# A change to a kernel

A Trainium2 kernel in raw Bass for eight cores. Each change is traced through the code before it is run; then its result is given, and at the end why.

## The inputs

From the reference program:

~~~python
kernel_name = 'mk_prb_d1_jaxref_1024_b3e958'
def setup_inputs(seed: int = 0):
    np.random.seed(seed)
    _w = jnp.asarray
    def _L0_attn_setup():
        import jax, jax.numpy as jnp
        import numpy as np
        EMBED_DIM = 1024
        NUM_HEADS = 16
        HEAD_DIM = EMBED_DIM // NUM_HEADS
        key = jax.random.key(seed)
        k1, k2, k3 = jax.random.split(key, 3)
        B, S, E = (2, 2048, EMBED_DIM)
        x = jax.random.normal(k1, (B, S, E), dtype=jnp.float32)
        w_qkv = jax.random.normal(k2, (3 * E, E), dtype=jnp.float32) * (1.0 / np.sqrt(E))
        w_out = jax.random.normal(k3, (E, E), dtype=jnp.float32) * (1.0 / np.sqrt(E))
        return {'x': x, 'w_qkv': w_qkv, 'w_out': w_out}
    _L0_attn_in = _L0_attn_setup()
    def _L0_ffn_setup():
        import jax, jax.numpy as jnp
        import numpy as np
        B, S, D, H, E, K = (4, 2048, 1024, 4096, 4, 2)
        key = jax.random.key(seed)
        ks = jax.random.split(key, 7)
        s1 = 1.0 / np.sqrt(D)
        s2 = 1.0 / np.sqrt(H)
        return {'x': jax.random.normal(ks[0], (B, S, D), jnp.float32), 'w1': jax.random.uniform(ks[1], (E, D, H), jnp.float32, -s1, s1), 'b1': jax.random.uniform(ks[2], (E, H), jnp.float32, -s1, s1), 'w2': jax.random.uniform(ks[3], (E, H, D), jnp.float32, -s2, s2), 'b2': jax.random.uniform(ks[4], (E, D), jnp.float32, -s2, s2), 'wr': jax.random.uniform(ks[5], (D, E), jnp.float32, -s1, s1), 'br': jax.random.uniform(ks[6], (E,), jnp.float32, -s1, s1)}
    _L0_ffn_in = _L0_ffn_setup()
    _d = {
        "L0_attn_x": _L0_attn_in["x"],
        "L0_attn_w_qkv": _L0_attn_in["w_qkv"],
        "L0_attn_w_out": _L0_attn_in["w_out"],
        "L0_ffn_w1": _L0_ffn_in["w1"],
        "L0_ffn_b1": _L0_ffn_in["b1"],
        "L0_ffn_w2": _L0_ffn_in["w2"],
        "L0_ffn_b2": _L0_ffn_in["b2"],
        "L0_ffn_wr": _L0_ffn_in["wr"],
        "L0_ffn_br": _L0_ffn_in["br"],
    }
    _x0 = _d["L0_attn_x"]
    _d["L0_attn_x"] = jax.random.normal(jax.random.fold_in(jax.random.key(seed), 1), (8, 2048, 1024), dtype=_x0.dtype)
    del _x0
    return _d
~~~

## The kernel

This version passes the check below. Parts that the changes do not touch are left out, as marked.

~~~python
import contextlib
import numpy as np
import concourse.bass as bass
import concourse.mybir as mybir
from concourse.bass_utils import run_bass_kernel_spmd
F32 = mybir.dt.float32
BF16 = mybir.dt.bfloat16
I32 = mybir.dt.int32
AF = mybir.ActivationFunctionType
ALU = mybir.AluOpType
AX = mybir.AxisListType
S = 2048
D = 1024
NE = 4
HID = 4096
NTS = 16
NDC = 8
NPAIR = 8
CAP = 1152
ENGINES = ("sync", "gpsimd", "tensor", "vector", "scalar")
class _Plan:
    def __init__(self):
        self.blocks = [{e: [] for e in ENGINES}]
        self.conds = {}
    def brk(self, cond=None):
        self.blocks.append({e: [] for e in ENGINES})
        if cond is not None:
            self.conds[len(self.blocks) - 1] = cond
    def emit(self, eng, fn):
        self.blocks[-1][eng].append(fn)
    def run(self, nc):
# ... lines 32 to 35 left out
            def body(e, ops):
                if cond is None:
                    for f in ops:
                        f(e)
                else:
                    with e.If(cond(e)):
                        for f in ops:
                            f(e)
# ... lines 44 to 49 left out
def build_nc():
    nc = bass.Bass("TRN2", target_bir_lowering=False)
    x_h = nc.dram_tensor("x", [S, D], F32, kind="ExternalInput")
    wqk_h = nc.dram_tensor("wqk", [NPAIR, 128, 2048], F32, kind="ExternalInput")
    wv_h = nc.dram_tensor("wv", [2, 128, 4096], F32, kind="ExternalInput")
    wo_h = nc.dram_tensor("wo", [128, 8192], F32, kind="ExternalInput")
    w1_h = nc.dram_tensor("w1", [NE, D, HID], F32, kind="ExternalInput")
    b1_h = nc.dram_tensor("b1", [NE, HID], F32, kind="ExternalInput")
    w2_h = nc.dram_tensor("w2", [NE, HID, D], F32, kind="ExternalInput")
    b2_h = nc.dram_tensor("b2", [NE, D], F32, kind="ExternalInput")
    wr_h = nc.dram_tensor("wrt", [NE, D], F32, kind="ExternalInput")
    br_h = nc.dram_tensor("br", [NE], F32, kind="ExternalInput")
    y_h = nc.dram_tensor("y", [S, D], F32, kind="ExternalOutput")
    xn_h = nc.dram_tensor("xn_tm", [S, D], BF16, kind="Internal")
    base = (nc.sbuf_base + 31) // 32 * 32
    def at(name, shape, dt, off):
        return nc.alloc_sbuf_tensor_at(name, shape, dt, offset=base + off)
    top = [0]
    def small(name, shape, dt=F32):
        size = 2 if dt == BF16 else 4
        for s in shape[1:]:
            size *= s
        t = at(name, shape, dt, top[0])
        top[0] += (size + 31) // 32 * 32
        return t
# ... lines 75 to 85 left out
    c0125 = small("c0125", [128, 1])
    cneg1 = small("cneg1", [128, 1])
    cm05 = small("cm05", [128, 1])
    br_bc = small("br_bc", [128, 4])
# ... lines 90 to 125 left out
    g2b = small("g2b", [128, 64], BF16)
    g3b = small("g3b", [128, 64], BF16)
    idx_sb = small("idx_sb", [128, 64], I32)
    gate_sb = small("gate_sb", [128, 64])
    SMALL = 14080
    assert top[0] <= SMALL, top[0]
    o_xn, o_v, o_g, o_qk = SMALL, SMALL + 32768, SMALL + 65536, SMALL + 81920
    o_p = o_qk + 16384
    o_cat = o_p + 24576
    o_wv = o_cat + 32768
    o_wp = o_wv + 16384
    o_xg = o_wp + 8192
    xn_fm = at("xn_fm", [128, NDC * S], BF16, o_xn)
    v_sb = at("v_sb", [128, NTS * NPAIR * 192], BF16, o_v)
    q_sb = [at(f"q{i}", [128, S], BF16, o_qk + 8192 * i) for i in range(2)]
    k_sb = [at(f"k{i}", [128, S], BF16, o_qk + 4096 + 8192 * i) for i in range(2)]
    p_sb = [at(f"p{i}", [128, 1024], BF16, o_p + 2048 * i) for i in range(3)]
    rcp = at("rcp", [128, 512], F32, o_p + 6144)
    coefT = at("coefT", [128, S], BF16, o_p + 20480)
    cat = at("cat", [128, NPAIR * S], BF16, o_cat)
    wv = [at(f"wv{i}", [128, 4096], BF16, o_wv + 8192 * i) for i in range(2)]
    wo = at("wo_sb", [128, 8192], BF16, o_wv)
    wp = [at(f"wp{i}", [128, 2048], BF16, o_wp + 4096 * i) for i in range(2)]
    wr_bc = at("wr_bc", [128, 4096], F32, o_xg)
    junk = at("junk", [128, 1024], BF16, o_xg + 16384)
    ohB = at("ohB", [128, 64 * 80], BF16, o_xg)
    ohA = [at(f"ohA{i}", [128, 2048], BF16, o_xg + 10240 + 4096 * i) for i in range(2)]
    xt_off = [o_wv + 8192 + 4096 * t for t in range(2)] + [o_p + 4096 * t for t in range(6)] + \
        [o_cat + 4096 * t for t in range(8)]
    xt = [at(f"xt{t}", [128, 2048], F32, xt_off[t]) if t % 2 == 0 else None for t in range(NTS)]
    xr = [at(f"xr{i}", [128, 1024], F32, o) for i, o in
          enumerate((o_wp, o_wp + 4096, o_p + 16384))]
    w1b = [at(f"w1b{i}", [128, 4096], BF16, o_xn + 8192 * i) for i in range(4)]
    h_sb = at("h_sb", [128, 16 * CAP], BF16, o_v)
    gacc = at("gacc", [128, 1024], F32, o_v + 36864)
    c8 = at("c8", [8, 1024], F32, o_p + 16384)
    cst = at("cst", [128, 1024], BF16, o_wp + 6144)
    dst4 = [at(f"dst{i}", [128, 1024], F32, o_cat + 36864 + 4096 * i) for i in range(4)]
    gw = at("gw", [128, 4096], BF16, o_v + 40960)
    w2b = [at(f"w2b{i}", [128, 4096], BF16, o_qk + 8192 * i) for i in range(4)]
    yacc = at("yacc", [128, 9 * 1024], F32, o_cat)
    xg = at("xg", [128, 8 * CAP], BF16, o_xg)
    xstA = [at(f"xstA{i}", [128, 1024], BF16, o_p + 8192 + 2048 * i) for i in range(4)]
    xstB = [at(f"xstB{i}", [128, 1024], BF16, o_cat + 36864 + 2048 * i) for i in range(9)]
    assert o_xg + 18432 <= nc.sbuf_top - base, (o_xg + 18432, nc.sbuf_top - base)
    def xtile(ts):
        return xt[ts - ts % 2][:, (ts % 2) * 1024:(ts % 2 + 1) * 1024]
    P01 = nc.alloc_psum_tensor("P01", [128, 1024], F32)
    P23 = nc.alloc_psum_tensor("P23", [128, 1024], F32)
    P45 = nc.alloc_psum_tensor("P45", [128, 1024], F32)
    P67 = nc.alloc_psum_tensor("P67", [128, 1024], F32)
    SB = [P01, P23]
    FB = [P67[:, 0:512], P67[:, 512:1024]]
    ctx = contextlib.ExitStack()
    names = ["SX", "SWR", "SWO", "SXN", "SB2", "ST", "SV", "SS", "SG", "SXT", "SGW"]
    for pre, n in (("SXD", 8), ("SWV", 2), ("SWQ", 2), ("SXR", 3), ("SY", 3), ("SA", 2),
                   ("SGA", 9), ("SWA", 4), ("SWB", 4), ("SCD", 4)):
        names += [f"{pre}{i}" for i in range(n)]
    sem = {n: ctx.enter_context(nc.semaphore(n)) for n in names}
    C = {n: 0 for n in sem}
    P = _Plan()
    def W(eng, s, v):
        if v > 0:
            P.emit(eng, lambda e, s=s, v=v: e.wait_ge(sem[s], v))
    def I(eng, s, fn, n=1):
        if n >= 16 and C[s] > 0:
            W(eng, s, C[s])
        C[s] += n
        v = C[s]
        P.emit(eng, lambda e, fn=fn, s=s, n=n: fn(e).then_inc(sem[s], n))
        return v
    def E(eng, fn):
        P.emit(eng, fn)
    def VD(fn):
        E("vector", fn)
        E("vector", lambda v: v.drain())
    for j in range(8):
        I("sync", f"SXD{j}", lambda e, j=j: e.dma_start(
            xt[2 * j][:].rearrange("p (t d) -> p t d", d=1024),
            x_h.ap()[j * 256:(j + 1) * 256, :].rearrange("(t p) d -> p t d", p=128)), 16)
        if j == 0:
            v_b1 = I("sync", "SX", lambda e: e.dma_start(
                b1st[:].rearrange("r (k c) -> r k c", k=4),
                b1_h.ap().rearrange("k (r c) -> r k c", r=32)), 16)
            v_wr = I("sync", "SX", lambda e: e.dma_start(
                wr_bc[0:1, :], wr_h.ap().rearrange("(a k) d -> a (k d)", a=1)), 16)
            v_br = I("sync", "SWR", lambda e: e.dma_start(
                br_bc[:], bass.AP(br_h, 0, [[0, 128], [1, 4]])), 16)
    v_wq = {}
    def load_wqk(hp):
        v_wq[hp] = I("gpsimd", f"SWQ{hp % 2}", lambda g: g.dma_start(wp[hp % 2][:], wqk_h.ap()[hp]), 16)
    def load_wv(i):
        I("gpsimd", f"SWV{i}", lambda g: g.dma_start(wv[i][:], wv_h.ap()[i]), 16)
    def _consts1(g):
        g.memset(ident[:], 1.0)
# ... lines 221 to 281 left out
    guard = [("SS", v_wb[6]), ("SS", v_wb[7])]
# ... lines 283 to 291 left out
    def group(key, pre, mms, evict):
# ... lines 293 to 306 left out
        return gen()
    def qk_group(hp, tt, isq, eng="vector"):
        w = wp[hp % 2]
        dst = (q_sb if isq else k_sb)[hp % 2]
        o = 0 if isq else 128
        def pre():
            return [(f"SWQ{hp % 2}", v_wq[hp])] + [xn_ev[ts] for ts in range(tt * 4, tt * 4 + 4)]
# ... lines 314 to 317 left out
        def evict(bank, v):
            W("vector", "ST", v)
            e = I("vector", "SV", lambda d: d.tensor_copy(dst[:, tt * 512:(tt + 1) * 512], bank))
            (q_ev if isq else k_ev)[(hp, tt)] = ("SV", e)
            return ("SV", e)
        return group(("q" if isq else "k", hp, tt), pre, mms, evict)
    def v_group(half, ts, on_act):
        def pre():
            return [(f"SWV{half}", 16), xn_ev[ts]]
# ... lines 327 to 330 left out
        def evict(bank, v):
            dst = bass.AP(v_sb, (ts * NPAIR + half * 4) * 192,
                          [[NTS * NPAIR * 192, 128], [192, 4], [128, 2], [1, 64]])
            src = bank.rearrange("p (g h c) -> p g h c", g=4, h=2)
            if on_act:
                W("scalar", "ST", v)
                r = ("SS", I("scalar", "SS", lambda s: s.activation(dst, src, AF.Identity)))
            else:
                W("vector", "ST", v)
                r = ("SV", I("vector", "SV", lambda d: d.tensor_copy(dst, src)))
            v_ev[(half, ts)] = r
            return r
        return group(("v", half, ts), pre, mms, evict)
    def run_all(g):
        for _ in g:
            pass
    def logit(ts, k, half):
        if (ts, k, half) == (0, 0, 0):
            W("vector", "SS", v_wb[7])
            W("vector", "SWR", C["SWR"])
            W("vector", "SG", v_c2)
        if half == 0:
            E("vector", lambda v: v.drain())
        E("vector", lambda v: v.scalar_tensor_tensor(
            junk[:, half * 512:(half + 1) * 512], xtile(ts)[:, half * 512:(half + 1) * 512], mv[:, 2 * ts:2 * ts + 1],
            wr_bc[:, k * 1024 + half * 512:k * 1024 + (half + 1) * 512],
            ALU.subtract, ALU.mult,
            accum_out=lraw[:, half * 64 + ts * 4 + k:half * 64 + ts * 4 + k + 1]))
    xnb = [at(f"xnb{i}", [128, 1024], BF16, o_qk + 8192 + 2048 * i) for i in range(4)]
    def norm_stats(j):
        W("vector", f"SXD{j}", 16)
        for ts in (2 * j, 2 * j + 1):
# ... lines 363 to 368 left out
        for ts in (2 * j, 2 * j + 1):
# ... lines 370 to 372 left out
        sl = slice(2 * j, 2 * j + 2)
        E("vector", lambda v: v.drain())
        v_ng = I("vector", "SV", lambda v: v.tensor_scalar_mul(nmr_a[:, sl], mv3[:, sl, 0], -1.0))
        W("scalar", "SV", v_mv)
        E("scalar", lambda s: s.activation(std_a[:, sl], mv3[:, sl, 1], AF.Ln, bias=ceps[:, 0:1]))
        E("scalar", lambda s: s.drain())
        v_r = I("scalar", "SS", lambda s: s.activation(
            r_a[:, sl], std_a[:, sl], AF.Exp, scale=cm05[:, 0:1]))
        W("gpsimd", "SS", v_r)
        W("gpsimd", "SV", v_ng)
        return I("gpsimd", "SG", lambda g: g.tensor_tensor(
            nmr_a[:, sl], nmr_a[:, sl], r_a[:, sl], ALU.mult))
    def norm_rows(ts, v_nm):
        W("scalar", "SG", v_nm)
        if ts >= 4:
            W("scalar", "ST", v_tr[ts - 4])
            W("scalar", "SXN", 16 * (ts - 3))
        v_xn[ts] = I("scalar", "SS", lambda s: s.activation(
            xnb[ts % 4][:], xtile(ts), AF.Identity, bias=nmr_a[:, ts:ts + 1], scale=r_a[:, ts:ts + 1]))
        W("sync", "SS", v_xn[ts])
        if ts >= 1:
            W("sync", "SXN", C["SXN"])
        C["SXN"] += 16
        E("sync", lambda e: e.dma_start(
            xn_h.ap()[ts * 128:(ts + 1) * 128, :], xnb[ts % 4][:]).then_inc(sem["SXN"], 16))
    def transpose_in(ts):
        tb = SB[ts % 2]
        W("tensor", "SS", v_xn[ts])
        W("tensor", *trg[ts % 2])
        for dc in range(NDC):
            fn = (lambda t, dc=dc: t.matmul(
                tb[:, dc * 128:(dc + 1) * 128], xnb[ts % 4][:, dc * 128:(dc + 1) * 128],
                identb[:], start=True, stop=True))
            if dc < NDC - 1:
                E("tensor", fn)
            else:
                v_tr[ts] = I("tensor", "ST", fn)
    def transpose_out(ts):
        eng = "vector" if ts % 2 == 0 else "scalar"
        W(eng, "ST", v_tr[ts])
        dst = bass.AP(xn_fm, ts * 128, [[NDC * S, 128], [S, NDC], [1, 128]])
        src = SB[ts % 2][:].rearrange("p (c t) -> p c t", t=128)
        if ts % 2 == 0:
            xn_ev[ts] = ("SV", I("vector", "SV", lambda v: v.tensor_copy(dst, src)))
        else:
            xn_ev[ts] = ("SS", I("scalar", "SS", lambda s: s.activation(dst, src, AF.Identity)))
        trg[ts % 2] = xn_ev[ts]
    first_logits = [(ts, k, half) for ts in (0, 1, 2, 3, 8) for k in range(NE) for half in range(2)]
    for j in range(10):
# ... lines 422 to 433 left out
                run_all(v_group(0, ts, True))
            if j % 2 == 1:
                run_all(qk_group(0, (j - 3) // 2, False))
                run_all(qk_group(0, (j - 3) // 2, True))
        if j < 8:
            transpose_in(2 * j)
            transpose_in(2 * j + 1)
        for _ in range((0, 0, 4, 5, 5, 5, 5, 5, 5, 6)[j]):
            logit(*first_logits.pop(0))
        if j == 5:
            E("vector", lambda v: v.drain())
            v_t01 = I("vector", "SV", lambda v: v.memset(cnt[:, 0:1], 0.0))
            W("gpsimd", "SV", v_t01)
            load_wv(1)
    steps = [(hp, qt, kb) for hp in range(NPAIR) for qt in range(4) for kb in range(4 * qt + 4)]
    n_st = len(steps)
    v_qk, v_exp, v_msk, v_av = {}, {}, {}, {}
    v_mult = {}
    last_mult = [("SV", C["SV"])]
    W("scalar", "SV", C["SV"])
    W("scalar", "SG", v_c2)
    W("tensor", "SG", v_c2)
    W("vector", "SG", v_c2)
    W("vector", "SXN", C["SXN"])
    def geom(i):
        hp, qt, kb = steps[i]
        jd = max(kb - 4 * qt, 0)
        return hp, qt, kb, 128 * jd, 512 - 128 * jd
    def need(key):
        while key not in done:
            fill(1)
    def emit_qk(i):
        hp, qt, kb, qo, n = geom(i)
        need(("k", hp, kb // 4))
        need(("q", hp, qt))
        sb = SB[i % 2]
        if i >= 2:
            W("tensor", "SS", v_exp[i - 2])
        else:
            W("tensor", *trg[i % 2])
        if kb % 4 == 0:
            W("tensor", *k_ev[(hp, kb // 4)])
        if kb == 0:
            W("tensor", *q_ev[(hp, qt)])
        for h in range(2):
            fn = (lambda t, h=h: t.matmul(
                sb[:, h * 512:h * 512 + n],
                k_sb[hp % 2][h * 64:h * 64 + 64, kb * 128:(kb + 1) * 128],
                q_sb[hp % 2][h * 64:h * 64 + 64, qt * 512 + qo:(qt + 1) * 512],
                start=True, stop=True))
            if h == 0:
                E("tensor", fn)
            else:
                v_qk[i] = I("tensor", "ST", fn)
    def emit_exp(i):
        hp, qt, kb, qo, n = geom(i)
        W("scalar", "ST", v_qk[i])
        if i >= 3:
            W("scalar", "ST", v_av[i - 3])
        src = SB[i % 2][:].rearrange("p (h c) -> p h c", h=2)[:, :, 0:n]
        dst = p_sb[i % 3][:].rearrange("p (h c) -> p h c", h=2)[:, :, 0:n]
        v_exp[i] = I("scalar", "SS", lambda s: s.activation(
            dst, src, AF.Exp, bias=cneg8[:, 0:1], scale=c0125[:, 0:1]))
        if kb >= 4 * qt:
            W("vector", "SS", v_exp[i])
            d = p_sb[i % 3][:].rearrange("p (h c) -> p h c", h=2)[:, :, 0:128]
            m = bass.AP(tri_bf, 0, [[128, 128], [0, 2], [1, 128]])
            v_msk[i] = I("vector", "SV", lambda v: v.tensor_tensor(d, d, m, ALU.mult))
    def emit_av(i):
        hp, qt, kb, qo, n = geom(i)
        if i in v_msk:
            W("tensor", "SV", v_msk[i])
        else:
            W("tensor", "SS", v_exp[i])
        half = hp // 4
        need(("v", half, kb))
        W("tensor", *v_ev[(half, kb)])
        if kb == 0:
            W("tensor", *last_mult[0])
        st, sp = kb == 0, kb == 4 * qt + 3
        p = p_sb[i % 3]
        o = (kb * NPAIR + hp) * 192
        for h in range(2):
            fn = (lambda t, h=h: t.matmul(
                P45[:, h * 512 + qo:(h + 1) * 512], v_sb[:, o + h * 64:o + h * 64 + 128],
                p[:, h * 512:h * 512 + n], start=st, stop=sp))
            if h == 0:
                E("tensor", fn)
            else:
                v_av[i] = I("tensor", "ST", fn)
        if sp:
            W("scalar", "ST", v_av[i])
            W("scalar", *last_mult[0])
            E("scalar", lambda s: s.activation(rcp[0:64, :], P45[64:128, 0:512], AF.Ln))
            v_ln = I("scalar", "SS", lambda s: s.activation(rcp[64:128, :], P45[0:64, 512:1024], AF.Ln))
            W("scalar", "SS", v_ln)
            v_rx = I("scalar", "SS", lambda s: s.activation(rcp[:], rcp[:], AF.Exp, scale=cneg1[:, 0:1]))
            W("vector", "SS", v_rx)
            if dveq:
                E("vector", lambda v: v.drain())
            v_m = 0
            for h in range(2):
                r = slice(h * 64, h * 64 + 64)
                v_m = I("vector", "SV", lambda v, r=r, h=h: v.tensor_tensor(
                    cat[r, hp * S + qt * 512:hp * S + (qt + 1) * 512],
                    P45[r, h * 512:(h + 1) * 512], rcp[r, :], ALU.mult))
            v_mult[(hp, qt)] = v_m
            last_mult[0] = ("SV", v_m)
    fq = []
    popped = [0]
    def fill(n):
        while n > 0 and fq:
            try:
                next(fq[0])
                popped[0] += 1
                n -= 1
            except StopIteration:
                fq.pop(0)
        assert n <= 0 or not fq
    dveq = []
    for ts in (9, 10, 11, 12, 13, 14, 15, 4, 5, 6, 7):
        for k in range(NE):
            for half in range(2):
                dveq.append(lambda ts=ts, k=k, half=half: logit(ts, k, half))
    lgt3 = lgt[:].rearrange("p (t k) -> p t k", k=4)
    rt = {}
    def r_logits():
        E("vector", lambda v: v.drain())
        VD(lambda v: v.tensor_tensor(lgt[:], lraw[:, 0:64], lraw[:, 64:128], ALU.add))
        VD(lambda v: v.tensor_tensor(lgt3, lgt3, bass.AP(r_a, 0, [[16, 128], [1, 16], [0, 4]]), ALU.mult))
        VD(lambda v: v.tensor_tensor(lgt3, lgt3, bass.AP(br_bc, 0, [[4, 128], [0, 16], [1, 4]]), ALU.add))
    def r_max():
        VD(lambda v: v.tensor_reduce(m1a[:], lgt3, AX.X, ALU.max))
        v_d = I("vector", "SV", lambda v: v.tensor_tensor(
            g2a[:].rearrange("p (t k) -> p t k", k=4), lgt3,
            bass.AP(m1a, 0, [[16, 128], [1, 16], [0, 4]]), ALU.subtract))
        W("scalar", "SV", v_d)
        rt["ex"] = I("scalar", "SS", lambda s: s.activation(exa[:], g2a[:], AF.Exp))
    l_e = bass.AP(lgt, 0, [[64, 128], [4, 16], [1, 4], [0, 4]])
    l_j = bass.AP(lgt, 0, [[64, 128], [4, 16], [0, 4], [1, 4]])
    cmpa4 = cmpa[:].rearrange("p (t e j) -> p t e j", e=4, j=4)
    cmpb4 = cmpb[:].rearrange("p (t e j) -> p t e j", e=4, j=4)
    def r_cmp():
        E("vector", lambda v: v.tensor_tensor(cmpa4, l_j, l_e, ALU.is_gt))
        VD(lambda v: v.tensor_tensor(cmpb4, l_j, l_e, ALU.is_equal))
        VD(lambda v: v.tensor_tensor(cmpb4, cmpb4, bass.AP(lowt, 0, [[16, 128], [0, 16], [4, 4], [1, 4]]),
                                     ALU.mult))
        VD(lambda v: v.tensor_tensor(cmpa[:], cmpa[:], cmpb[:], ALU.add))
    def r_mask():
        VD(lambda v: v.tensor_reduce(cnt[:], cmpa[:].rearrange("p (q j) -> p q j", j=4), AX.X, ALU.add))
        VD(lambda v: v.tensor_single_scalar(mask2[:], cnt[:], 1.5, ALU.is_le))
    def r_gate():
        W("vector", "SS", rt["ex"])
        VD(lambda v: v.tensor_tensor(g2a[:], exa[:], mask2[:], ALU.mult))
        VD(lambda v: v.tensor_reduce(Sa[:], g2a[:].rearrange("p (t k) -> p t k", k=4), AX.X, ALU.add))
        VD(lambda v: v.reciprocal(rSa[:], Sa[:]))
    def r_gate2():
        VD(lambda v: v.tensor_tensor(
            agate[:].rearrange("p (t k) -> p t k", k=4), g2a[:].rearrange("p (t k) -> p t k", k=4),
            bass.AP(rSa, 0, [[16, 128], [1, 16], [0, 4]]), ALU.mult))
        coef3 = coef[:].rearrange("p (t k) -> p t k", k=8)
        E("vector", lambda v: v.memset(coef3[:, :, 4:8], 1.0))
        E("vector", lambda v: v.memset(coefT[:], 0.0))
        rt["coef"] = I("vector", "SV", lambda v: v.tensor_scalar(
            coef3[:, :, 0:4], agate[:].rearrange("p (t k) -> p t k", k=4), -1.0, 1.0, ALU.mult, ALU.add))
        fq.insert(1 if fq else 0, rank_group())
    def rank_group():
        def gen():
            bank_i[0] += bank_i[0] % 2
            bank_i[0] += 2
            W("tensor", *guard[0])
            W("tensor", *guard[1])
            W("tensor", "SV", rt["coef"])
            E("tensor", lambda t: t.matmul(FB[0][:, 0:64], tri[:], mask2[:], start=True, stop=True))
# ... lines 608 to 610 left out
            v_e = I("vector", "SV", lambda v: v.tensor_copy(totf[:], FB[1][:, 0:64]))
            guard[0] = guard[1] = ("SV", v_e)
            dveq[0:0] = [r_cum, r_slot, r_pos, r_hot, r_split] + [(lambda c=c: r_val(c)) for c in range(5)] + \
                [(lambda e_=e_, k=k: r_low(e_, k)) for e_ in range(NE) for k in range(4)]
            yield
        return gen()
    def r_cum():
        E("vector", lambda v: v.drain())
        E("vector", lambda v: v.tensor_copy(tid_f[:], tid_i[:]))
        VD(lambda v: v.tensor_copy(cumA[:], totf[:]))
        bufs = [cumA, cumB]
        for lev in range(4):
            d = 4 << lev
            src, dst = bufs[lev % 2], bufs[(lev + 1) % 2]
            E("vector", lambda v, src=src, dst=dst, d=d: v.tensor_copy(dst[:, 0:d], src[:, 0:d]))
            VD(lambda v, src=src, dst=dst, d=d: v.tensor_tensor(
                dst[:, d:64], src[:, d:64], src[:, 0:64 - d], ALU.add))
# ... lines 628 to 642 left out
    def r_pos():
        VD(lambda v: v.tensor_copy(posi[:], posf[:]))
        VD(lambda v: v.tensor_single_scalar(posi[:], posi[:], 7, ALU.arith_shift_right))
        VD(lambda v: v.tensor_copy(hib[:], posi[:]))
        VD(lambda v: v.scalar_tensor_tensor(lob[:], hib[:], -128.0, posf[:], ALU.mult, ALU.add))
        for tt in range(4):
            fq.insert(1 if fq else 0, coef_group(tt))
    def r_hot():
        W("vector", "SG", v_c2)
        VD(lambda v: v.tensor_tensor(
            hot[:].rearrange("p (q t) -> p q t", t=16), bass.AP(hib, 0, [[64, 128], [1, 64], [0, 16]]),
            bass.AP(iotb, 0, [[128, 128], [0, 64], [1, 16]]), ALU.is_equal))
    def r_split():
        VD(lambda v: v.tensor_copy(g1b[:], agate[:]))
        VD(lambda v: v.tensor_tensor(cumA[:], agate[:], g1b[:], ALU.subtract))
        VD(lambda v: v.tensor_copy(g2b[:], cumA[:]))
        VD(lambda v: v.tensor_tensor(cumB[:], cumA[:], g2b[:], ALU.subtract))
        VD(lambda v: v.tensor_copy(g3b[:], cumB[:]))
    def r_val(c):
# ... lines 662 to 665 left out
        elif c == 1:
            E("vector", lambda v: v.tensor_tensor(
                bass.AP(ohB, c * 16, [[5120, 128], [320, 16], [80, 4], [1, 16]]),
                hot[:].rearrange("p (s e t) -> p s e t", e=4, t=16),
                bass.AP(iotb, 0, [[128, 128], [1, 16], [0, 4], [0, 16]]), ALU.mult))
        else:
            g = (g1b, g2b, g3b)[c - 2]
            E("vector", lambda v: v.tensor_tensor(
                dst, src, bass.AP(g, 0, [[64, 128], [1, 64], [0, 16]]), ALU.mult))
    v_oh = {}
    def r_low(e_, k):
        if k == 0:
            E("vector", lambda v: v.drain())
            if e_ >= 2:
                need(("oh", e_ - 2))
                W("vector", "ST", v_oh[e_ - 2])
        rt[("low", e_)] = I("vector", "SV", lambda v: v.tensor_tensor(
            ohA[e_ % 2][:, k * 512:(k + 1) * 512].rearrange("p (s m) -> p s m", m=128),
            bass.AP(iotb, 0, [[128, 128], [0, 4], [1, 128]]),
            bass.AP(lob, k * 16 + e_, [[64, 128], [4, 4], [0, 128]]), ALU.is_equal))
        if k == 3:
            fq.insert(1 if fq else 0, oh_group(e_))
    def oh_group(e_):
        def pre():
            return [("SV", rt[("low", e_)])]
# ... lines 691 to 694 left out
        def evict(bank, v):
            v_oh[e_] = v
            W("vector", "ST", v)
            E("vector", lambda d: d.drain())
            VD(lambda d: d.tensor_copy(cmpa[:, 0:80], bank[:, 0:80]))
            E("vector", lambda d: d.scalar_tensor_tensor(
                cmpa[:, 80:96], cmpa[:, 16:32], 128.0, cmpa[:, 0:16], ALU.mult, ALU.add))
            VD(lambda d: d.tensor_tensor(cmpa[:, 96:112], cmpa[:, 32:48], cmpa[:, 48:64], ALU.add))
            E("vector", lambda d: d.tensor_copy(idx_sb[:, e_ * 16:(e_ + 1) * 16], cmpa[:, 80:96]))
            rt["idx"] = I("vector", "SV", lambda d: d.tensor_tensor(
                gate_sb[:, e_ * 16:(e_ + 1) * 16], cmpa[:, 96:112], cmpa[:, 64:80], ALU.add))
            return ("SV", rt["idx"])
        return group(("oh", e_), pre, mms, evict)
    def coef_group(tt):
        def gen():
            b = bank_i[0] % 2
            bank_i[0] += 1
            W("tensor", *guard[b])
            W("tensor", "SV", rt["coef"])
            v_t = 0
            for k in range(4):
                ts = tt * 4 + k
                v_t = I("tensor", "ST", lambda t, ts=ts, k=k: t.matmul(
                    FB[b][0:8, k * 128:(k + 1) * 128], coef[:, ts * 8:ts * 8 + 8], ident[:],
                    start=True, stop=True))
            sl = slice(tt * 512, (tt + 1) * 512)
            W("vector", "ST", v_t)
            VD(lambda v: v.tensor_copy(coefT[0:8, sl], FB[b][0:8, :]))
            E("vector", lambda v: v.tensor_tensor(coefT[64:72, sl], FB[b][0:8, :], coefT[0:8, sl], ALU.subtract))
            v_e = I("vector", "SV", lambda v: v.tensor_copy(coefT[32:40, sl], coefT[0:8, sl]))
            guard[b] = ("SV", v_e)
            rt["coefT"] = v_e
            yield
        return gen()
    for f in (r_logits, r_max, r_cmp, r_mask, r_gate, r_gate2):
        dveq.append(f)
    v_xr, v_yst, v_oe = {}, {}, {}
    def load_xr(ts):
        b = ts % 3
        if ts >= 3:
            W("sync", f"SY{b}", v_yst[ts - 3])
        v_xr[ts] = I("sync", f"SXR{b}", lambda e: e.dma_start(
            xr[b][:], x_h.ap()[ts * 128:(ts + 1) * 128, :]), 16)
    def store_y(ts, e):
        W("sync", "SV", e)
        v_yst[ts] = I("sync", f"SY{ts % 3}", lambda s: s.dma_start(
            y_h.ap()[ts * 128:(ts + 1) * 128, :], xr[ts % 3][:]), 16)
        if ts + 3 < NTS:
            load_xr(ts + 3)
    def o_group(ts, half):
        def pre():
            return [("SWO", 16), ("SV", v_mult[(NPAIR - 1, ts // 4)])]
        mms = [lambda t, bank, ec=ec: t.matmul(
            bank, cat[:, ec * S + ts * 128:ec * S + (ts + 1) * 128],
            wo[:, ec * 1024 + half * 512:ec * 1024 + (half + 1) * 512],
            start=(ec == 0), stop=(ec == NDC - 1)) for ec in range(NDC)]
        def evict(bank, v):
            if half == 0:
                W("vector", f"SXR{ts % 3}", v_xr[ts])
            W("vector", "ST", v)
            e = I("vector", "SV", lambda d: d.tensor_tensor(
                xr[ts % 3][:, half * 512:(half + 1) * 512], bank,
                xr[ts % 3][:, half * 512:(half + 1) * 512], ALU.add))
            if half == 1:
                store_y(ts, e)
            return ("SV", e)
        return group(("o", ts, half), pre, mms, evict)
    w1v, w2v, xgv = {}, {}, {}
    def emit_w1(step, b):
        e_, u = divmod(step, 2)
        w1v[(step, b)] = I("gpsimd", f"SWA{b}", lambda g: g.dma_start(
            w1b[b][:].rearrange("p (dc hh) -> p dc hh", hh=512),
            w1_h.ap()[e_, :, u * 2048 + b * 512:u * 2048 + (b + 1) * 512]
            .rearrange("(dc p) hh -> p dc hh", p=128)), 16)
    def emit_w2(step, b):
        e_, u = divmod(step, 2)
        r0 = u * 2048 + b * 512
        w2v[(step, b)] = I("gpsimd", f"SWB{b}", lambda g: g.dma_start(
            w2b[b][:].rearrange("p (hc d2) -> p hc d2", d2=1024),
            w2_h.ap()[e_, r0:r0 + 512, :].rearrange("(hc p) d2 -> p hc d2", p=128)), 16)
    def gather(q, t, buf, free=0):
        W("gpsimd", "SXT", free)
        return I("gpsimd", f"SGA{t}", lambda g: g.indirect_dma_start(
            buf[:], None, xn_h.ap(), bass.IndirectOffsetOnAxis(idx_sb[:, q:q + 1], 0)), 16)
    def transpose_rows(t, buf, v_ga):
        W("sync", f"SGA{t}", v_ga)
        C["SXT"] += 16
        E("sync", lambda s: s.dma_start_transpose(
            bass.AP(xg, t * 128, [[8 * CAP, 128], [CAP, 8], [1, 128]]), buf[:]).then_inc(sem["SXT"], 16))
    pair_fill = {hp: [] for hp in range(NPAIR)}
    for hp in range(NPAIR - 1):
        a = []
        for tt in range(4):
            a += [qk_group(hp + 1, tt, False), qk_group(hp + 1, tt, True)]
        if hp < 4:
            vs = [v_group(1, ts, False) for ts in range(4 * hp, 4 * hp + 4)]
            a = [x for pr in zip(a[0::2], a[1::2], vs) for x in pr]
        pair_fill[hp] = [(x, 8) for x in a]
    def cost(i):
        hp, qt, kb, qo, n = geom(i)
        return 0.14 + 2 * n * 0.00095 + (2.0 if kb == 0 else 0.0)
    emit_qk(0)
    emit_qk(1)
    emit_exp(0)
    dacc = 0.0
    first_rows = list(range(9))
    o_early = [[0, 1], [2, 3], [4]]
    for i in range(n_st):
        hp, qt, kb = steps[i]
        if qt == 0 and kb == 0:
            while fq and hp > 0:
                fill(1)
            fq.extend(g for g, _ in pair_fill[hp])
            tot = sum(u for _, u in pair_fill[hp])
            cum, csum_ = 0.0, sum(cost(k) for k in range(i, i + 40))
            popped[0] = 0
            if hp < NPAIR - 2:
                W("gpsimd", "ST", C["ST"])
                load_wqk(hp + 2)
            if hp == 4:
                W("gpsimd", "ST", C["ST"])
                I("gpsimd", "SWO", lambda g: g.dma_start(wo[:], wo_h.ap()), 16)
            if hp == NPAIR - 1:
                W("gpsimd", "ST", C["ST"])
        if i + 2 < n_st:
            emit_qk(i + 2)
        if i + 1 < n_st:
            emit_exp(i + 1)
        cum += cost(i)
        if hp < NPAIR - 1:
            fill(max(0, int(round(tot * min(1.0, cum / (0.92 * csum_)))) - popped[0]))
        else:
            fill(3 if kb else 10)
        dacc += 1.25
        while dacc >= 1.0:
            dacc -= 1.0
            if dveq:
                dveq.pop(0)()
        emit_av(i)
        last = kb == 4 * qt + 3
        if hp == 4 and qt == 3 and kb == 8:
            assert not dveq and ("oh", NE - 1) in done
            W("gpsimd", "SV", rt["idx"])
            W("gpsimd", "SXN", C["SXN"])
        if hp == 5 and kb == 0 and qt != 1 and first_rows:
            W("gpsimd", "SXT", C["SXT"])
            W("gpsimd", "ST", v_av[i])
            for t in first_rows[:4]:
                transpose_rows(t, xstA[t % 4], gather(t, t, xstA[t % 4]))
            del first_rows[:4]
        if hp == NPAIR - 1 and last:
            if qt == 0:
                W("sync", "ST", C["ST"])
                W("sync", "SV", C["SV"])
                for ts in range(3):
                    load_xr(ts)
                emit_w1(0, 0)
                emit_w1(0, 1)
            if qt < 3:
                fq.extend(o_group(ts, half) for ts in o_early[qt] for half in range(2))
    xgv[0] = C["SXT"]
    while fq:
        fill(1)
    o_late = [ts for ts in range(NTS) if ts > o_early[2][-1]]
    W("gpsimd", "ST", C["ST"])
    W("gpsimd", *last_mult[0])
    emit_w1(0, 2)
    emit_w1(0, 3)
    for g_ in guard + last_mult:
        W("tensor", *g_)
    PH = [P45[:, 0:512], P45[:, 512:1024], P67[:, 0:512], P67[:, 512:1024]]
    PY = [P01, P23]
    def ffn(slot0, ntiles, first):
        n = 3 if ntiles % 3 == 0 else 2
        N = ntiles * 128 // n
        state = {"h": 0, "y": 0, "c": 0, "gw": 0, "ts": 0}
        geluv, evict, hblk, ylast = {}, {}, {}, {}
        def tile_q(e_, t):
            return e_ * 16 + slot0 // 128 + t
        def gathers(e_):
            return {t: gather(tile_q(e_, t), t, xstB[t], C["SXT"]) for t in range(ntiles)}
        def transposes(e_, v_ga):
            for t in range(ntiles):
                transpose_rows(t, xstB[t], v_ga[t])
            xgv[e_] = C["SXT"]
        def scatter(e_, t, v_st):
            W("gpsimd", "SV", v_st)
            if t == 0 and e_ > 0:
                W("gpsimd", "SA0", C["SA0"])
                W("gpsimd", "SA1", C["SA1"])
            if t == 0 and e_ == 3:
                for k in range(4):
                    W("gpsimd", f"SCD{k}", C[f"SCD{k}"])
            q = tile_q(e_, t)
            I("gpsimd", "SA%d" % (t % 2), lambda g: g.indirect_dma_start(
                y_h.ap(), bass.IndirectOffsetOnAxis(idx_sb[:, q:q + 1], 0),
                yacc[:, t * 1024:(t + 1) * 1024], None, compute_op=ALU.add), 16)
        def emit_h(step):
# ... lines 893 to 895 left out
            for hc in range(16):
# ... lines 897 to 899 left out
                for k in range(n):
                    i = state["h"]
                    bank = PH[i % 4]
                    if i >= 4:
                        W("tensor", "SS", geluv[i - 4])
                    v_g = 0
                    for dc in range(NDC):
# ... lines 907 to 911 left out
                        if dc == NDC - 1:
                            v_g = I("tensor", "ST", fn)
                        else:
                            E("tensor", fn)
                    W("scalar", "ST", v_g)
                    col = e_ * 32 + u * 16 + hc
                    geluv[i] = I("scalar", "SS", lambda s, hc=hc, k=k, bank=bank, col=col: s.activation(
                        h_sb[:, hc * CAP + k * N:hc * CAP + (k + 1) * N],
                        bank[:, 0:N], AF.Gelu, bias=b1_sb[:, col:col + 1]))
                    state["h"] += 1
                if hc % 4 == 3:
                    hblk[(step, b)] = v_g
                if first and step == 6 and hc % 2 and state["ts"] < NTS:
                    dense()
                if first and step == 0 and o_late:
                    o_tile(o_late.pop(0))
                if first and step == 0 and hc % 4 == 1:
                    W("gpsimd", "ST", v_g)
                    emit_w2(0, hc // 4)
        def py_next():
            i = state["y"]
            if i >= 2:
                W("tensor", "SV", evict[i - 2])
            state["y"] += 1
            return i, PY[i % 2]
        def g_rows(mms, add=False):
            i, pt = py_next()
            v_g = 0
            for half in range(2):
                for k, (grp, col, rhs, o, st, sp) in enumerate(mms):
                    fn = (lambda t, grp=grp, col=col, rhs=rhs, o=o, st=st, sp=sp, half=half: t.matmul(
                        pt[32 * grp:32 * grp + 32, half * 512:(half + 1) * 512],
                        bass.AP(hfake, col, [[128, 128], [0, 32]]),
                        rhs[:, o + half * 512:o + (half + 1) * 512], start=st, stop=sp))
                    if half == 1 and k == len(mms) - 1:
                        v_g = I("tensor", "ST", fn)
                    else:
                        E("tensor", fn)
            W("vector", "ST", v_g)
            if add:
                E("vector", lambda v: v.drain())
                evict[i] = I("vector", "SV", lambda v: v.tensor_tensor(gacc[:], pt[:], gacc[:], ALU.add))
            else:
                evict[i] = I("vector", "SV", lambda v: v.tensor_copy(gacc[:], pt[:]))
            return v_g
        def g_sum(e_, v_gacc):
            i, pt = py_next()
            W("tensor", "SV", v_gacc)
            v_g = 0
            for half in range(2):
                v_g = I("tensor", "ST", lambda t, half=half: t.matmul(
                    pt[0:8, half * 512:(half + 1) * 512], sel[:, e_ * 8:e_ * 8 + 8],
                    gacc[:, half * 512:(half + 1) * 512], start=True, stop=True))
            W("vector", "ST", v_g)
            if not state["c"]:
                W("vector", "SB2", 16)
            state["c"] = 1
            E("vector", lambda v: v.drain())
            evict[i] = I("vector", "SV", lambda v: v.tensor_tensor(c8[:], pt[0:8, :], c8[:], ALU.add))
        def o_tile(ts):
            i, pt = py_next()
            v_o = 0
            for ec in range(NDC):
                for half in range(2):
                    fn = (lambda t, ec=ec, half=half: t.matmul(
                        pt[:, half * 512:(half + 1) * 512],
                        cat[:, ec * S + ts * 128:ec * S + (ts + 1) * 128],
                        wo[:, ec * 1024 + half * 512:ec * 1024 + (half + 1) * 512],
                        start=(ec == 0), stop=(ec == NDC - 1)))
                    if ec == NDC - 1 and half == 1:
                        v_o = I("tensor", "ST", fn)
                    else:
                        E("tensor", fn)
            W("vector", f"SXR{ts % 3}", v_xr[ts])
            W("vector", "ST", v_o)
            evict[i] = I("vector", "SV", lambda v: v.tensor_tensor(
                xr[ts % 3][:], pt[:], xr[ts % 3][:], ALU.add))
            store_y(ts, evict[i])
        def c_init():
            for b in range(3):
                W("vector", f"SY{b}", C[f"SY{b}"])
            E("vector", lambda v: v.memset(cst[:], 0.0))
            v_c8 = I("vector", "SV", lambda v: v.memset(c8[:], 0.0))
            W("sync", "SV", v_c8)
            I("sync", "SB2", lambda e: e.dma_start(c8[4:8, :], b2_h.ap()), 16)
            for b in range(3):
                W("gpsimd", f"SY{b}", C[f"SY{b}"])
        def load_gw(c):
            W("gpsimd", "ST", state["gw"])
            state["gwv"] = I("gpsimd", "SGW", lambda g: g.dma_start(
                gw[:].rearrange("p (hc d) -> p hc d", d=1024),
                w2_h.ap()[NE - 1, c * 512:(c + 1) * 512, :]
                .rearrange("(hc p) d -> p hc d", p=128)), 16)
        def c_final():
            E("vector", lambda v: v.drain())
            VD(lambda v: v.tensor_copy(cst[0:8, :], c8[:]))
            E("vector", lambda v: v.tensor_tensor(cst[32:40, :], c8[:], cst[0:8, :], ALU.subtract))
            state["cst"] = I("vector", "SV", lambda v: v.tensor_copy(cst[64:72, :], cst[0:8, :]))
            W("vector", "SXT", C["SXT"])
        def dense():
# ... lines 1012 to 1027 left out
            I("gpsimd", f"SCD{ts % 4}", lambda g: g.dma_start(
                y_h.ap()[ts * 128:(ts + 1) * 128, :], dst4[ts % 4][:], accum_op=ALU.add), 16)
        def emit_y(step):
            e_, u = divmod(step, 2)
            v_ga = 0
            if first and step == 0:
                c_init()
            for t in range(ntiles):
                if first and step < 6 and t == 1:
                    g_rows([(b, e_ * 32 + u * 16 + 4 * b + j, w2b[b], j * 1024, j == 0, j == 3)
                            for j in range(4) for b in range(4)])
                    v_ga = C["SV"]
                if first and step < 4 and t in (4, 8):
                    W("tensor", "SGW", state["gwv"])
                    state["gw"] = g_rows([(j, 3 * 32 + (2 * step + t // 8) * 4 + j, gw, j * 1024, True, True)
                                          for j in range(4)], add=(t == 8))
                    v_ga = C["SV"]
                if first and step < 6 and t == 2:
                    g_sum(e_, v_ga)
                if first and step < 4 and t in (0, 4):
                    load_gw(2 * step + t // 4)
                if first and step == 6 and state["ts"] < NTS:
                    dense()
                i, pt = py_next()
# ... lines 1052 to 1116 left out
_CACHE = {}
# ... lines 1118 to 1131 left out
    wo = np.ascontiguousarray(
        wout.reshape(1024, 8, 128).transpose(2, 1, 0).reshape(128, 8192))
# ... lines 1134 to 1144 left out
~~~

## The check

Each version is built for the chip and then run in the instruction-level simulator with its race detector on. The run must end, and the outputs must be finite and agree with the reference within bounds. A version can fail by a data race, a semaphore race, a deadlock, NaN or inf, wrong values, a read of memory that it has not written, or a refusal by the build. The simulator fills memory that was never written with NaN and refuses most reads of bytes that still belong to an earlier tile.

## Change 1, to the kernel above

~~~diff
--- before.py
+++ after.py
@@ -141,6 +141,7 @@
     k_sb = [at(f"k{i}", [128, S], BF16, o_qk + 4096 + 8192 * i) for i in range(2)]
     p_sb = [at(f"p{i}", [128, 1024], BF16, o_p + 2048 * i) for i in range(3)]
     rcp = at("rcp", [128, 512], F32, o_p + 6144)
+    usb = [at(f"usb{i}", [128, 1024], F32, o) for i, o in enumerate((o_wv, o_p + 16384, o_qk))]
     coefT = at("coefT", [128, S], BF16, o_p + 20480)
     cat = at("cat", [128, NPAIR * S], BF16, o_cat)
     wv = [at(f"wv{i}", [128, 4096], BF16, o_wv + 8192 * i) for i in range(2)]
@@ -449,7 +450,9 @@
     n_st = len(steps)
     v_qk, v_exp, v_msk, v_av = {}, {}, {}, {}
     v_mult = {}
-    last_mult = [("SV", C["SV"])]
+    last_u = [("SV", C["SV"])] * 2
+    u_read = [("SG", C["SG"])]
+    pend = []
     W("scalar", "SV", C["SV"])
     W("scalar", "SG", v_c2)
     W("tensor", "SG", v_c2)
@@ -508,8 +511,6 @@
         half = hp // 4
         need(("v", half, kb))
         W("tensor", *v_ev[(half, kb)])
-        if kb == 0:
-            W("tensor", *last_mult[0])
         st, sp = kb == 0, kb == 4 * qt + 3
         p = p_sb[i % 3]
         o = (kb * NPAIR + hp) * 192
@@ -517,28 +518,34 @@
             fn = (lambda t, h=h: t.matmul(
                 P45[:, h * 512 + qo:(h + 1) * 512], v_sb[:, o + h * 64:o + h * 64 + 128],
                 p[:, h * 512:h * 512 + n], start=st, stop=sp))
+            if kb == 0:
+                W("tensor", *last_u[h])
             if h == 0:
                 E("tensor", fn)
             else:
                 v_av[i] = I("tensor", "ST", fn)
         if sp:
-            W("scalar", "ST", v_av[i])
-            W("scalar", *last_mult[0])
-            E("scalar", lambda s: s.activation(rcp[0:64, :], P45[64:128, 0:512], AF.Ln))
-            v_ln = I("scalar", "SS", lambda s: s.activation(rcp[64:128, :], P45[0:64, 512:1024], AF.Ln))
-            W("scalar", "SS", v_ln)
-            v_rx = I("scalar", "SS", lambda s: s.activation(rcp[:], rcp[:], AF.Exp, scale=cneg1[:, 0:1]))
-            W("vector", "SS", v_rx)
-            if dveq:
-                E("vector", lambda v: v.drain())
-            v_m = 0
+            u = usb[0 if hp < 4 else 1 if hp < NPAIR - 1 else 2]
+            W("vector", "ST", v_av[i])
+            W("vector", *u_read[0])
             for h in range(2):
-                r = slice(h * 64, h * 64 + 64)
-                v_m = I("vector", "SV", lambda v, r=r, h=h: v.tensor_tensor(
-                    cat[r, hp * S + qt * 512:hp * S + (qt + 1) * 512],
-                    P45[r, h * 512:(h + 1) * 512], rcp[r, :], ALU.mult))
-            v_mult[(hp, qt)] = v_m
-            last_mult[0] = ("SV", v_m)
+                last_u[h] = ("SV", I("vector", "SV", lambda v, h=h: v.tensor_copy(
+                    u[:, h * 512:(h + 1) * 512], P45[:, h * 512:(h + 1) * 512])))
+            pend.append(lambda: normalise(hp, qt, u, last_u[1]))
+    def normalise(hp, qt, u, copied):
+        W("scalar", *copied)
+        W("scalar", *u_read[0])
+        E("scalar", lambda s: s.activation(rcp[0:64, :], u[64:128, 0:512], AF.Ln))
+        v_ln = I("scalar", "SS", lambda s: s.activation(rcp[64:128, :], u[0:64, 512:1024], AF.Ln))
+        W("scalar", "SS", v_ln)
+        v_rx = I("scalar", "SS", lambda s: s.activation(rcp[:], rcp[:], AF.Exp, scale=cneg1[:, 0:1]))
+        W("gpsimd", "SS", v_rx)
+        for h in range(2):
+            r = slice(h * 64, h * 64 + 64)
+            v_mult[(hp, qt)] = I("gpsimd", "SG", lambda g, r=r, h=h: g.tensor_tensor(
+                cat[r, hp * S + qt * 512:hp * S + (qt + 1) * 512],
+                u[r, h * 512:(h + 1) * 512], rcp[r, :], ALU.mult))
+        u_read[0] = ("SG", v_mult[(hp, qt)])
     fq = []
     popped = [0]
     def fill(n):
@@ -743,7 +750,7 @@
             load_xr(ts + 3)
     def o_group(ts, half):
         def pre():
-            return [("SWO", 16), ("SV", v_mult[(NPAIR - 1, ts // 4)])]
+            return [("SWO", 16), ("SG", v_mult[(NPAIR - 1, ts // 4)])]
         mms = [lambda t, bank, ec=ec: t.matmul(
             bank, cat[:, ec * S + ts * 128:ec * S + (ts + 1) * 128],
             wo[:, ec * 1024 + half * 512:ec * 1024 + (half + 1) * 512],
@@ -811,20 +818,23 @@
             if hp < NPAIR - 2:
                 W("gpsimd", "ST", C["ST"])
                 load_wqk(hp + 2)
-            if hp == 4:
-                W("gpsimd", "ST", C["ST"])
-                I("gpsimd", "SWO", lambda g: g.dma_start(wo[:], wo_h.ap()), 16)
-            if hp == NPAIR - 1:
-                W("gpsimd", "ST", C["ST"])
+        if hp == 4 and qt == 0 and kb == 2:
+            W("gpsimd", "ST", C["ST"])
+            W("gpsimd", *u_read[0])
+            I("gpsimd", "SWO", lambda g: g.dma_start(wo[:], wo_h.ap()), 16)
         if i + 2 < n_st:
             emit_qk(i + 2)
         if i + 1 < n_st:
             emit_exp(i + 1)
+        while pend:
+            pend.pop(0)()
         cum += cost(i)
         if hp < NPAIR - 1:
             fill(max(0, int(round(tot * min(1.0, cum / (0.92 * csum_)))) - popped[0]))
         else:
             fill(3 if kb else 10)
+        if hp == NPAIR - 1 and qt and kb == 3:
+            fq.extend(o_group(ts, half) for ts in o_early[qt - 1] for half in range(2))
         dacc += 1.25
         while dacc >= 1.0:
             dacc -= 1.0
@@ -846,21 +856,22 @@
             if qt == 0:
                 W("sync", "ST", C["ST"])
                 W("sync", "SV", C["SV"])
+                W("sync", "SG", C["SG"])
                 for ts in range(3):
                     load_xr(ts)
                 emit_w1(0, 0)
                 emit_w1(0, 1)
-            if qt < 3:
-                fq.extend(o_group(ts, half) for ts in o_early[qt] for half in range(2))
     xgv[0] = C["SXT"]
+    while pend:
+        pend.pop(0)()
     while fq:
         fill(1)
     o_late = [ts for ts in range(NTS) if ts > o_early[2][-1]]
     W("gpsimd", "ST", C["ST"])
-    W("gpsimd", *last_mult[0])
+    W("gpsimd", *last_u[1])
     emit_w1(0, 2)
     emit_w1(0, 3)
-    for g_ in guard + last_mult:
+    for g_ in guard + last_u:
         W("tensor", *g_)
     PH = [P45[:, 0:512], P45[:, 512:1024], P67[:, 0:512], P67[:, 512:1024]]
     PY = [P01, P23]
@@ -927,6 +938,7 @@
                     o_tile(o_late.pop(0))
                 if first and step == 0 and hc % 4 == 1:
                     W("gpsimd", "ST", v_g)
+                    W("gpsimd", *u_read[0])
                     emit_w2(0, hc // 4)
         def py_next():
             i = state["y"]
@@ -970,6 +982,7 @@
             evict[i] = I("vector", "SV", lambda v: v.tensor_tensor(c8[:], pt[0:8, :], c8[:], ALU.add))
         def o_tile(ts):
             i, pt = py_next()
+            W("tensor", "SG", v_mult[(NPAIR - 1, ts // 4)])
             v_o = 0
             for ec in range(NDC):
                 for half in range(2):
~~~

### Trace

1. The diff, in order.
 - Adds `usb[0..2]`, 4096 B each, at `o_wv`, `o_p + 16384` and `o_qk`.
 - Replaces `last_mult` with `last_u` (two SV tuples), `u_read` (SG) and `pend`.
 - In `emit_av`, each `kb == 0` matmul waits on `last_u[h]`.
 - At `sp`, the vector engine copies P45 (banks 4 and 5) to `u`. `normalise` is deferred: scalar Ln and Exp into `rcp`, then gpsimd multiplies into `cat` on SG.
 - `o_group` waits on SG instead of SV.
 - The `wo` load moves to hp 4, qt 0, kb 2. The gpsimd ST wait at the start of hp 7 goes.
 - `pend` is popped after `emit_exp(i + 1)`, and once more after the loop.
 - `o_early` groups are queued at kb 3 of the next qt.
 - The sync engine waits on SG before `load_xr`. `emit_w1(0,2)` waits on `last_u[1]`, and the tensor engine waits on `guard + last_u`.
 - `emit_w2` waits on `u_read`. `o_tile` waits on SG.

2. Space, relative to `o_p`: `p_sb` 0..6144, `rcp` 6144..8192, `xstA` 8192..16384, `usb[1]` 16384..20480, `coefT` 20480..24576. `usb[1]` ends exactly where `coefT` starts. `usb[0]` is the first half of `wv[0]` and of the front of `wo`. `usb[2]` is exactly `q_sb[0]` (2048 × 2 = 4096 B). No total grows.

3. Is `usb[0]` free at its first write (hp 0, qt 0, kb 3)? `wv[0]` is read only by `v_group(0, ts, True)` in the prologue. The copy waits `W("vector", "ST", v_av[i])`, and matmuls complete in program order (the Trainium skill, TensorE page). `xt[0]` begins at `o_wv + 8192`, outside the buffer. Free.

4. Is `usb[0]` finished before `wo` overwrites it? The last user is (3,3), whose closure is appended at the last step of hp 3. It is popped at hp 4, kb 0, setting `u_read`. The load comes at kb 2 behind `W("gpsimd", *u_read[0])`. The `wv[1]` readers were drained by `while fq and hp > 0` and are covered by the ST wait.

5. `usb[1]`, hp 4 to 6: `xt[6]` lay there, and its logits leave `dveq` by about step 70 (88 entries at 1.25 a step), while hp 4 starts at step 160. Its next owner is `xr[2]`, loaded after `W("sync", "SG", C["SG"])` at hp 7, qt 0, kb 3. `normalise(6,3)` was emitted at hp 7, kb 0, so that count covers it. `c8` comes later, behind SY waits.

6. `usb[2]`, hp 7: `q_sb[0]` served hp 6, and hp 7 uses `q_sb[1]`. `pair_fill[6]` also writes index 1. The first copy waits on an hp 7 `v_av`, issued after all hp 6 QK matmuls. The next owner, `w2b[0]`, is closed by the `u_read` wait in `emit_h`. That same wait covers `rcp` under `w2b[2]`.

7. Closures: `lambda: normalise(hp, qt, u, last_u[1])` holds `hp`, `qt` and `u` of one `emit_av` call. `last_u[1]` is read late, at the pop. The pop precedes the next `emit_av`, so the value is still this tile's second copy. After the last step the closing `while pend` handles (7,3). Correct values reach the scalar wait.

8. `rcp` and `u` reuse. Scalar waits on `copied` and on the previous `u_read` before Ln. Exp waits on `v_ln`. gpsimd waits on `v_rx`. The vector copy of the next tile waits on `u_read`, which names the previous tile's second multiply. SG gets +1 from each of the two multiplies, so the count requires both. The two multiplies touch disjoint partitions, so the Q7 warning of the Trainium skill (GPSIMD page) about reading another core's output does not bite.

9. P45: at kb 0, h 0 waits on copy 0 (bank 4) and h 1 on copy 1 (bank 5). While copy 1 reads bank 5, the tensor engine may write only bank 4. Scalar no longer touches P45. No bank is shared.

10. `cat` now has a gpsimd writer over the xt tiles of ts 8 to 15, which vector logits read. Was the removed `drain` needed? cat column block hp equals tile ts 8 + hp. ts 8 logits finish in the prologue, and step 0 pops `logit(9,0,0)`, which begins with a `drain` before the first copy at step 3. ts 9 is done near step 7, against the hp 1 write after step 43; ts 15 near step 45, against hp 7. Later drains lie between, then copy SV → scalar → SS → gpsimd. Ordered.

11. The removed ST wait at hp 7: `emit_w1(0,0)` and `(0,1)` overwrite `xn_fm` at hp 7, qt 0, kb 3. What holds gpsimd? `normalise(6,3)` waits on SS, which follows the copy after the last hp 6 AV. Are the last `qk_group(7, ..)` matmuls before that AV? `tot` is 64. The hp 6 cost is about 5.6 + 33.1 + 8 = 46.7, and 8% of it is 3.7. The final three steps cost 0.87 + 0.63 + 0.38 = 1.88, so the full quota of 64 is filled with at least three steps left. `group`'s generator is left out; the quota of 8 units matches eight contraction matmuls. On the printed pacing those matmuls precede the last AV, so the chain covers the reads.

12. `o_group`: ts 0 to 3 are queued at qt 1 and qt 2, and ts 4 at qt 3. `v_mult[(7,0)]` exists from qt 1, kb 0 and `v_mult[(7,1)]` from qt 2, kb 0. Keys are present. `o_tile` waits per tile on SG for ts 5 to 15, all set after the final pop.

13. Entering the FFN: PY = P01/P23 has no wait for its first two uses. `last_u[1]` follows the last AV, which waits on its exp or mask, so exp reads of both banks are over. PH banks are covered by `guard` and `last_u`.

14. Deadlock: every new wait names a value already emitted. The gpsimd ST wait before `load_wqk` covers tensor work emitted before the pending normalise, and that work needs only earlier SG counts. No cycle can form.

15. Legality: gpsimd reads fp32 SBUF `u` and `rcp` on equal partitions and writes bf16 SBUF; no PSUM operand. The vector copy has one PSUM input and fp32 output. Ln from partitions 64:128 to 0:64 keeps the earlier shape, with SBUF in place of PSUM. Arithmetic stays fp32 until `cat`.

16. Weighing: no fault follows from the printed lines. The riskiest new access is the w1 load over `xn_fm` without its former ST wait, closed by `W("gpsimd", "SS", v_rx)` in `normalise(6,3)` together with the 0.92 pacing. A slight doubt stays on the hidden generator's yield placement. The forecast is a pass.

Verdict before the run: it passes the check (chance of passing: 85 in 100).

### Result

The version failed with a data race.

~~~text
RaceCondition: Serialization hazard (Pool instruction with Q7 core 0 reading SBUF partitions 64-79 then Pool instruction with Q7 core 4 reading SBUF partitions 64-79): the earlier instruction is Pool instruction #89 and engine Pool is only synchronized with Pool instructions through #86 when the current instruction issues; two Q7 cores both reading, or both writing, the same 16 SBUF partitions at the same time can corrupt data and hang the Pool engine (seen on trn2 hardware). Make the Pool engine wait for the earlier instruction's completion before it issues the current one.
Earlier instruction:
I-540 :  PL TensorTensor out=[dt.bfloat16@cat_112_set+1058304:[[16384, 64], [1, 512]]] in=[dt.float32@usb1_109_set+66048:[[1024, 64], [1, 512]], dt.float32@rcp_107_set+32768:[[512, 64], [1, 512]]] op=AluOpType.mult  update:S[SG]++1
Current instruction:
I-543 :  PL DMACopy out=[dt.bfloat16@xstA0_153_set:[[1024, 128], [1, 1024]]] in=[dt.bfloat16@xn_tm_set:[[1024, 2048], [1, 1024]], dt.int32@idx_sb_96_set:[[64, 128], [1, 1]], R[Pool_last_index]] queue=qPoolDynamic mode=Copy oob_is_err=True cce_op=AluOpType.bypass single_packet=False ant_dge_precooked=False  update:S[SGA0]+=16
~~~

## Trying a fix

The earlier instruction, I-540 (Pool #89), is the `h=1` multiply of `normalise(4, 3)`: `cat` offset 1058304 = 64 × 16384 + 4 × 2048 + 3 × 512. Cores are counted from its start partition, so core 0 reads partitions 64-79. That closure is popped at hp 5, qt 0, kb 0. The same step then emits I-543, `gather(0, 0, xstA[0])`, whose `idx_sb` read gives 64-79 to core 4. Pool is synchronised only through #86. Moving the multiply to gpsimd set this off; step 8 compared only the two multiplies. `gather` must wait on `u_read[0]`, which covers every call. The reverse order has the same slip: `normalise(5, 0)` follows four gathers whose SGA counts Pool never awaited. Its multiplies must wait on those.

~~~diff
--- before.py
+++ after.py
@@ -541,4 +541,6 @@
         v_rx = I("scalar", "SS", lambda s: s.activation(rcp[:], rcp[:], AF.Exp, scale=cneg1[:, 0:1]))
         W("gpsimd", "SS", v_rx)
+        for t in range(9):
+            W("gpsimd", f"SGA{t}", C[f"SGA{t}"])
         for h in range(2):
             r = slice(h * 64, h * 64 + 64)
@@ -782,4 +784,5 @@
     def gather(q, t, buf, free=0):
         W("gpsimd", "SXT", free)
+        W("gpsimd", *u_read[0])
         return I("gpsimd", f"SGA{t}", lambda g: g.indirect_dma_start(
             buf[:], None, xn_h.ap(), bass.IndirectOffsetOnAxis(idx_sb[:, q:q + 1], 0)), 16)
~~~

The SG count in `u_read[0]` needs both multiplies, so each gather starts after them. The SGA counts hold the next multiplies until all emitted gathers have landed. All counts belong to work already emitted, and the gathers need no later multiply, so no deadlock should arise. No space changes. The remaining risk is a fault hidden behind this one, such as the w1 load over `xn_fm` or an access in left-out FFN lines; a pass is likely. Chance of passing: 84 in 100.

The patched version passed the check.

The run confirms that the two hunks together clear the reported pair, and that nothing hidden behind it fails the check; the patched version was not run on a chip. The patch cures the fault with real completion waits. The SGA waits guard the reverse order, which no message showed, and neither hunk was tested alone. Given up is the overlap of a landing gather with the next multiplies. The multiplies stay on gpsimd.

## Why change 1 failed

Two Pool instructions in which different Q7 cores read, or write, the same 16 partitions need a completion wait or an explicit drain between them. The rule comes from the message; the Trainium skill (GPSIMD Engine Reference) gives the ground, that consecutive Pool instructions are no barrier between cores.

Before the change the multiplies ran on the vector engine, so no multiply with a start partition of 64 stood in front of the gathers. After it, only `W("gpsimd", "ST", v_av[i])` stands between: both SXT waits have value 0, which `W` drops, and that AV waits on `last_u`, the vector copies, not on the SG count of the multiply just popped. A chip could be harmed: corrupt data or a hung Pool engine.

The trace in hindsight. Step 8 is right that the two multiplies "touch disjoint partitions", but it let the Q7 warning rest there: it took the warning for stale reads alone and never looked at the next Pool instruction that reads SBUF. No step visited `gather(t, t, xstA[t % 4])`.

Step 16 is false where it says that "no fault follows from the printed lines". The printed code showed it: `r = slice(h * 64, h * 64 + 64)` starts one multiply at partition 64, `idx_sb[:, q:q + 1]` starts at 0, and the loop pops `pend` before the `hp == 5 and kb == 0` gathers with no SG wait between.

Step 15 checked operand legality and missed the core mapping. Step 11's arithmetic recounts correctly (46.7, 3.7, 1.88), but it rests the order of the w1 load on fill pacing. The failing run stopped before that load; the patched version, which keeps it as it was, passed with the race detector on. The buffer reasoning of steps 3 to 6 is contradicted by neither run.

To carry over. When compute moves to Pool, map the cores from each operand's start and check the Pool instructions before and after it, adjacent or not, that read or write SBUF, an indirect DMA's index read included.
